# A change to a kernel

A Trainium2 kernel in raw Bass. Each change is traced through the code before it is run; then its result is given, and at the end why.

## The inputs

From the reference program:

~~~python
kernel_name = 'mk_vit_tower_d2_tok_img512_r4_c2bea9'
~~~

The reference program's inputs, by name, type and shape:

~~~text
x: float32 [32, 3, 96, 96]
L0_tok_W_main: float32 [64, 768]
L0_tok_b_main: float32 [64]
L0_tok_W_sx: float32 [16, 768]
L0_tok_b_sx: float32 [16]
L0_tok_W_sy: float32 [16, 768]
L0_tok_b_sy: float32 [16]
L0_tok_ln_g: float32 [128]
L0_tok_ln_b: float32 [128]
L0_attn_Wq: float32 [128, 128]
L0_attn_Wk: float32 [128, 128]
L0_attn_Wv: float32 [128, 128]
L0_attn_Wo: float32 [128, 128]
L0_attn_W1: float32 [512, 128]
L0_attn_b1: float32 [512]
L0_attn_W2: float32 [128, 512]
L0_attn_b2: float32 [128]
L0_attn_g1: float32 [128]
L0_attn_be1: float32 [128]
L0_attn_g2: float32 [128]
L0_attn_be2: float32 [128]
L0_ffn_W1: float32 [128, 128]
L0_ffn_b1: float32 [128]
L0_ffn_W2: float32 [128, 128]
L0_ffn_b2: float32 [128]
L1_attn_K1_w: float32 [128, 128]
L1_attn_K1_b: float32 [128]
L1_attn_Q1_w: float32 [128, 128]
L1_attn_K2_w: float32 [128, 128]
L1_attn_K2_b: float32 [128]
L1_attn_Q2_w: float32 [128, 128]
L1_attn_V_w: float32 [128, 128]
L1_attn_lambda_q1: float32 [8, 1]
L1_attn_lambda_k1: float32 [8, 1]
L1_attn_lambda_q2: float32 [8, 1]
L1_attn_lambda_k2: float32 [8, 1]
L1_attn_gn_w: float32 [128]
L1_attn_gn_b: float32 [128]
L1_attn_out_w: float32 [128, 128]
L1_attn_out_b: float32 [128]
L1_ffn_ln1_g: float32 [128]
L1_ffn_ln1_b: float32 [128]
L1_ffn_wq: float32 [128, 128]
L1_ffn_wk: float32 [128, 128]
L1_ffn_wv: float32 [128, 128]
L1_ffn_wo: float32 [128, 128]
L1_ffn_ln2_g: float32 [128]
L1_ffn_ln2_b: float32 [128]
L1_ffn_wr: float32 [128, 64]
L1_ffn_w1: float32 [64, 128, 512]
L1_ffn_b1: float32 [64, 512]
L1_ffn_w2: float32 [64, 512, 128]
L1_ffn_b2: float32 [64, 128]
~~~

## The kernel

This version passes the check below. Parts that the changes do not touch are left out, as marked.

~~~python
from contextlib import ExitStack
import numpy as np
import concourse.bass as bass
from concourse import mybir
ALU = mybir.AluOpType
ACT = mybir.ActivationFunctionType
F32 = mybir.dt.float32
BF16 = mybir.dt.bfloat16
U32 = mybir.dt.uint32
AX_X = mybir.AxisListType.X
D = 128
H = 8
HD = D // H
QUADS = 4
IMG = 32
CH, PX, GRID = 3, 16, 6
SEQ = GRID * GRID
T = IMG * SEQ
NB = 4
IB = IMG // NB
TB = T // NB
TP = 96
TPB = TB // TP
NT = T // TP
PAIRS = IB // 2
HALF = 64
SROWS = HALF + SEQ
F0 = 512
FC = F0 // D
E, FF = 64, 512
CAP = 2 * (T * 2 // E)
SLOTS = E * CAP
ST = SLOTS // D
XW = D + 2
RING = 11
CHUNKS = (2, 6, 8, 8, 8, 8, 8, 8, 8)
NX = 4
NY = 8
LAG = 2
PART = 64
HEAD_WARM = 12
PACE = 3
WORK = 17088
WARM = 10
EPS = 1e-5
NOWHERE = 1.0e6
GSIZE = D // 4 * SEQ
CONST = {}
_at = 0
for _name, _n in (("ident", D), ("swap", D), ("order", D), ("group", D), ("parity", 2), ("cos", SEQ), ("sin", SEQ),
                  ("iota_e", E), ("before", TP), ("ones", TP), ("ids", 2 * NT)):
    CONST[_name] = (_at, _n)
    _at += _n
CONST_COLS = _at
BLOCKS = {}
_at = 0
for _name, _n in (("tok", 6), ("L0_attn_Wq", 1), ("L0_attn_Wq_rot", 1), ("L0_attn_Wk", 1), ("L0_attn_Wk_rot", 1),
                  ("L0_attn_Wv", 1), ("L0_attn_Wo", 1), ("L0_attn_W1", FC), ("L0_attn_W2", FC),
                  ("L0_ffn_W1", 1), ("L0_ffn_W2", 1), ("L1_attn_Q1_w", 1), ("L1_attn_K1_w", 1), ("L1_attn_Q2_w", 1),
                  ("L1_attn_K2_w", 1), ("L1_attn_V_w", 1), ("L1_attn_out_w", 1), ("L1_ffn_wq", 1), ("L1_ffn_wk", 1),
                  ("L1_ffn_wv", 1), ("L1_ffn_wo", 1)):
    BLOCKS[_name] = (_at, _n)
    _at += _n
NBLOCKS = _at
ROWS = ["L0_tok_ln_g", "L0_tok_ln_b", "L0_attn_g1", "L0_attn_be1", "L0_attn_b2", "L0_attn_g2", "L0_attn_be2",
        "L0_ffn_b2", "L1_attn_out_b", "L1_ffn_ln2_g", "L1_ffn_ln2_b"]
COLS = ["L0_attn_g1", "L0_attn_be1", "L0_ffn_b1", "L1_attn_K1_b", "L1_attn_K2_b", "L1_attn_gn_w", "L1_attn_gn_b",
        "L1_ffn_ln1_g", "L1_ffn_ln1_b", "L1_ffn_ln2_g", "L1_ffn_ln2_b"]
NCOLS = len(COLS) + FC + 1
LAMBDAS = ["L1_attn_lambda_q1", "L1_attn_lambda_k1", "L1_attn_lambda_q2", "L1_attn_lambda_k2"]
def constants():
    c = np.zeros((D, CONST_COLS), np.float32)
    def put(name, value):
        a, n = CONST[name]
        value = np.asarray(value, np.float32)
        c[:value.shape[0], a:a + n] = value
    put("ident", np.eye(D))
    f = np.arange(D)
    q, r = f // 32, f % 32
    partner = np.where(r < 16, f ^ 32, -1)
    swap = np.zeros((D, D))
    swap[partner[r < 16], f[r < 16]] = 1
    put("swap", swap)
    order = np.zeros((D, D))
    order[f, np.where(r < 16, 64 + 16 * q + r, 16 * q + r - 16)] = 1
    put("order", order)
    put("group", (f[:, None] // 32 == f[None, :] // 32))
    put("parity", np.stack([(f // HD) % 2 == 0, (f // HD) % 2 == 1], 1))
    half = HD // 2
    inv = (np.float32(1.0) / np.float32(10000.0) ** (np.arange(0, HD, 2, dtype=np.float32) / np.float32(HD)))
    angle = (np.arange(SEQ, dtype=np.float32)[:, None] * inv.astype(np.float32)[None, :]).astype(np.float32)
    d = f % HD
    put("cos", np.cos(angle)[:, d % half].T)
    put("sin", (np.sin(angle)[:, d % half] * np.where(d < half, -1.0, 1.0)).T)
    put("iota_e", np.tile(np.arange(E), (D, 1)))
    t = np.arange(TP)
    put("before", t[:, None] < t[None, :])
    put("ones", np.ones((D, TP)))
    ids = np.zeros((TP, NT, 2))
    n = np.arange(NT)[None, :]
    for k in range(2):
        ids[:, :, k] = 2 * ((n // TPB * TP + t[:, None]) * TPB + n % TPB) + k
    put("ids", ids.reshape(TP, -1))
    return c
def packed(ins):
    put = {"const": constants()}
    x = ins["x"].reshape(NB, IB, CH, GRID, PX, GRID, PX).transpose(2, 4, 6, 0, 1, 3, 5)
    put["patches"] = x.reshape(6, D, NB, TB).transpose(1, 2, 0, 3)
    hp = PX // 2
    w = np.zeros((QUADS, 2, PX, CH, PX, PX), ins["x"].dtype)
# ... lines 111 to 124 left out
    put["weights"] = np.concatenate([blocks[name].reshape(-1, D, D) for name in BLOCKS]).transpose(1, 0, 2)
    bias = np.stack([np.stack([ins["L0_tok_b_sx" if q < 2 else "L0_tok_b_sy"], ins["L0_tok_b_main"][PX * q:PX * q + PX]])
                     for q in range(QUADS)]).reshape(1, D)
    put["cols"] = np.concatenate([ins[name].reshape(1, D) for name in COLS] + [ins["L0_attn_b1"].reshape(FC, D), bias]).T
# ... lines 129 to 136 left out
ORDERS_FOUND = {
# ... lines 138 to 250 left out
def plan(engine):
    return [tuple((w.split(":")[0], int(w.split(":")[1]))) for w in ORDERS_FOUND[engine].split()]
ENGINES = ("pe", "act", "dve", "pool")
SOFT = ("rope_scores", "dif_scores", "dif_scores2", "moe_scores")
JOBS = {"tok_z": 1, "tok_shift": 1, "tok_turn": 1,
# ... lines 256 to 260 left out
def build(nc, ins, out):
    ORDER = {engine: plan(engine) for engine in ENGINES}
# ... lines 263 to 275 left out
    def counts(engine, steps):
        found, total = {}, 0
        for stage, b in ORDER[engine]:
            if stage in steps:
                total += steps[stage]
                found[stage, b] = total
        return found
    def by_part(engine, names):
        return {(s.split("_")[0], b): n for (s, b), n in counts(engine, dict.fromkeys(names, 1)).items()}
# ... lines 285 to 299 left out
    with ctx:
        def sb(name, shape, dt=F32):
            return ctx.enter_context(nc.sbuf_tensor(name, shape, dt))
        def sem(name):
            return ctx.enter_context(nc.semaphore(name))
        SC = PAIRS * 2 * SEQ
        scores = ctx.enter_context(nc.psum_tensor("scores", [D, QUADS, 512], F32))
        banks = [ctx.enter_context(nc.psum_tensor(f"bank{i}", [D, 512], F32)) for i in range(4)]
        bank_full = [sem(f"bank{i}_full") for i in range(4)]
        ring = sb("ring", [D, RING, 1024])
        cst = sb("cst", [D, CONST_COLS])
        def const(name, rows=D):
            a, n = CONST[name]
            return cst[0:rows, a:a + n]
        work = sb("work", [D, WORK])
        class Share:
            def __init__(self):
                self.at = 0
            def take(self, shape, dt=F32):
                n = int(np.prod(shape))
                a = work[:, self.at:self.at + n]
                self.at += n
                assert self.at <= WORK, self.at
                names = "abcdef"[:len(shape)]
                return a.rearrange(f"p ({' '.join(names)}) -> p {' '.join(names)}", **dict(zip(names, shape)))
# ... lines 325 to 341 left out
        xrows = third.take([E, XW])
        xe = third.take([NX, CAP])
        hT = third.take([NX, FC, CAP])
        ys = third.take([NY, D])
        gmT = third.take([NB, TB])[0:E]
        yT = third.take([NX, CAP])
# ... lines 348 to 393 left out
        xslot = nc.dram_tensor("slot_rows", [SLOTS, XW], F32, kind="Internal").ap()
        ytok = nc.dram_tensor("expert_rows", [2 * T, D], F32, kind="Internal").ap()
# ... lines 396 to 403 left out
        S = {n: sem(n) for n in names}
# ... lines 405 to 411 left out
        def bank(job):
            n = job_number[job]
            return banks[n % 4]
        def fill(pe, job):
            n = job_number[job]
            if n >= 4:
                name, count = taken(jobs[n - 4])
                pe.wait_ge(S[name], count)
            return banks[n % 4]
        def filled(job):
            return bank_full[job_number[job] % 4]
        def read(eng, job):
            n = job_number[job]
            eng.wait_ge(bank_full[n % 4], n // 4 + 1)
            return banks[n % 4]
# ... lines 427 to 449 left out
            def __init__(self, eng, s):
                self.eng, self.s, self.n = eng, s, 0
            def step(self, ins):
                ins.then_inc(self.s, 1)
                self.n += 1
            def link(self, ins):
                self.step(ins)
                self.eng.wait_ge(self.s, self.n)
            def settle(self):
                self.eng.wait_ge(self.s, self.n)
        def block_of(name, i=0):
            return wT[:, BLOCKS[name][0] + i, :]
        def row(name):
            return rows[:, ROWS.index(name), :].unsqueeze(1).broadcast_to([TP, TPB, D])
        def col(name):
            i = COLS.index(name)
            return cols[:, i:i + 1]
        def tiles(t, b):
            return t[:, TPB * b:TPB * b + TPB, :]
        def x_of(stage, b):
            return xT[:, 1 if stage.startswith("mix") else 0, b % 2, :]
        def grid(ap):
            return ap.rearrange("p (i r c) -> p i r c", r=GRID, c=GRID)
        def back_of(b):
            return ring[0:TP, b, 0:TPB * 2 * D].rearrange("p (n c) -> p n c", n=TPB)
        block = ctx.enter_context(nc.Block())
        @block.sync
        def _(sp):
# ... lines 478 to 480 left out
            sp.dma_start(cols[:, :], ins["cols"]).then_inc(S["cols_in"], 16)
            sp.dma_start(cst[:, :], ins["const"]).then_inc(S["const_in"], 16)
            for b in range(1, NB):
                sp.dma_start(patchT[:, b, :, :], ins["patches"][:, b, :, :]).then_inc(x_in[b], 16)
# ... lines 485 to 502 left out
            for c in range(len(CHUNKS)):
                at = slice(chunk_at[c], chunk_at[c + 1])
                sp.dma_start(xrows[0:CAP, at, :], xslot.rearrange("(s e) c -> s e c", e=E)[:, at, :]).then_inc(rows_here[c], 16)
            for e in range(RING, E):
                s = e % RING
                sp.wait_ge(S["y_full"], e - RING + 1)
                sp.dma_start(ring[:, s, :], ins["experts"][e]).then_inc(w_here[s], 16)
            sp.wait_ge(S["ys_ready"], E)
            for i in range(NY):
                sp.wait_ge(ys_gone[i], 16 * (E // NY))
            for b in range(NB):
                sp.dma_start(back_of(b).rearrange("p n c -> p (n c)"), ytok.rearrange("(b p m) c -> b p (m c)", b=NB, p=TP)[b]
                             ).then_inc(back_in[b], 16)
            for b in range(NB):
                sp.wait_ge(S["final_ready"], b + 1)
                sp.dma_start(out.rearrange("i s c -> (i s) c").rearrange("(n p) c -> p n c", p=TP)[:, TPB * b:TPB * b + TPB, :],
                             tiles(res, b)).then_inc(S["stored"], 16)
            sp.wait_ge(S["stored"], 16 * NB)
        @block.gpsimd
        def _(pool):
# ... lines 523 to 530 left out
            pool.wait_ge(S["const_in"], 16)
            pool.tensor_copy(before16[:, :], const("before", TP)).then_inc(S["before_made"], 1)
            def rsqrt(stage, b, twice=False):
                pool.wait_ge(S["var"], var_of[stage, b])
# ... lines 535 to 542 left out
                if not twice:
                    pool.tensor_tensor(n, n, r, ALU.mult).then_inc(S["rstd_ready"], 1)
                    return
                st.step(pool.tensor_tensor(n, n, r, ALU.mult))
# ... lines 547 to 550 left out
            for stage, b in ORDER["pool"]:
# ... lines 552 to 567 left out
                if stage == "tok_norm_a" and b == NB - 1:
                    pool.wait_ge(S["z_biased"], NB)
                    pool.memset(probs[:, :, :, :, :, SEQ:HALF], 0.0).then_inc(S["probs_pads"], 1)
                if stage == "src_norm_a" and b == NB - 1:
                    pool.wait_ge(x_in[NB - 1], 16)
                    st.link(pool.memset(mid[:, :, :], 0.0))
                    for k in range(2):
                        pool.dma_start(ytok.rearrange("(k p n) c -> k p (n c)", k=2, p=TP)[k], mid[:, :, :].rearrange("p n c -> p (n c)")
                                       ).then_inc(S["zero_in"], 16)
                if stage == "tok_norm_b":
                    pool.wait_ge(S["normed"], normed_count["tok", b])
                    if b == 0:
                        pool.wait_ge(S["rows_in"], 16)
                    st.link(pool.tensor_tensor(tiles(h, b), tiles(h, b), row("L0_tok_ln_g"), ALU.mult))
                    pool.tensor_tensor(tiles(h, b), tiles(h, b), row("L0_tok_ln_b"), ALU.add).then_inc(S["h_norm"], 1)
                if stage == "x2_norm_b":
                    pool.wait_ge(S["normed"], normed_count["x2", b])
                    st.link(pool.tensor_tensor(tiles(norm, b), tiles(norm, b), row("L0_attn_g2"), ALU.mult))
                    pool.tensor_tensor(tiles(norm, b), tiles(norm, b), row("L0_attn_be2"), ALU.add).then_inc(S["x2_ready"], 1)
                if stage == "rt_gate" and b < NB - 1:
                    pool.wait_ge(S["picked"], b + 1)
                    pool.wait_ge(S["run_ready"], b + 1)
# ... lines 590 to 596 left out
                if stage == "rt_count":
                    t = slice(TPB * b, TPB * b + TPB)
                    if b >= 2:
                        pool.wait_ge(slots_sent[b - 2], 16 * 2 * TPB)
                    st.link(pool.tensor_copy(xrow[:, b % 2, :, :, D], const("ids", TP).rearrange("p (n k) -> p n k", k=2)[:, t, :]))
                    pool.wait_ge(S["rows_doubled"], b + 1)
                    if b == 0:
# ... lines 604 to 606 left out
                    for n in range(TPB):
                        for k in range(2):
                            pool.indirect_dma_start(out=xslot[:, :], out_offset=bass.IndirectOffsetOnAxis(ap=flat_u[:, TPB * b + n, k:k + 1], axis=0),
                                                    in_=xrow[:, b % 2, n, k, :], in_offset=None, bounds_check=SLOTS - 1, oob_is_err=False
                                                    ).then_inc(slots_sent[b] if b < NB - 1 else last_sent[2 * n + k], 16)
                if stage == "rope_qk":
                    pool.wait_ge(S["rot_parts"], 4 * b + 2)
# ... lines 614 to 616 left out
                if stage == "gn_rstd":
                    pool.wait_ge(S["gn_back"], b + 1)
                    im = slice(IB * b, IB * b + IB)
                    st.link(pool.tensor_scalar(gn_s[:, 3, im], gn_s[:, 3, im], EPS, None, ALU.add))
                    st.link(pool.tensor_tensor(gn_s[:, 3, im], gn_s[:, 3, im], minus_half[:, 0:1].broadcast_to([D, IB]), ALU.pow))
                    pool.tensor_scalar(gn_s[:, 3, im], gn_s[:, 3, im], col("L1_attn_gn_w"), 0.0, ALU.mult, ALU.add
                                       ).then_inc(S["gn_ready"], 1)
                if stage == "x1_affine":
# ... lines 625 to 628 left out
                    pool.wait_ge(S["normed"], normed_count["x1", b])
                    st.link(pool.tensor_tensor(tiles(mid, b), tiles(norm, b), row("L0_attn_g1"), ALU.mult))
                    pool.tensor_tensor(tiles(mid, b), tiles(mid, b), row("L0_attn_be1"), ALU.add).then_inc(S["affine_ready"], 1)
            for e in range(E):
                pool.wait_ge(S["put_ready"], chunk_of[e] + 1)
                pool.wait_ge(S["ys_ready"], e + 1)
                pool.indirect_dma_start(out=ytok[:, :], out_offset=bass.IndirectOffsetOnAxis(ap=put_u[:, e:e + 1], axis=0),
                                        in_=ys[0:CAP, e % NY, :], in_offset=None, bounds_check=2 * T - 1, oob_is_err=False
                                        ).then_inc(ys_gone[e % NY], 16)
        @block.tensor
        def _(pe):
            def mm(o, a, b, start=True, stop=True):
                return nc.tensor.matmul(o, a, b, start=start, stop=stop)
            def turn(stage, b):
                job = (stage, b, 0)
                o = fill(pe, job)
                pe.wait_ge(S["normed"], normed_count[stage.split("_")[0], b])
                for i in range(TPB):
                    source = {"src_turn": src[:, TPB * b + i, :], "rt_turn": xrow[:, b % 2, i, 0, 0:D]}.get(stage, norm[:, TPB * b + i, :])
                    last = nc.tensor.transpose(o[:, TP * i:TP * i + TP], source, const("ident")[0:TP, 0:TP])
                last.then_inc(filled(job), 1)
            def features(job, w, b, n=None):
                o = fill(pe, job)
                x = x_of(job[0], b) if job[0] in ("net_in", "mix_in") else xTp[:, b % 2, 0:IB, 0:SEQ]
                mm(o[:, 0:TB], w, x).then_inc(filled(job), 1)
            def tokens(job, lhs, rhs_list, width=D, open_=False):
                o = banks[job_number[job] % 4] if open_ else fill(pe, job)
                for i in range(TPB):
                    for k, rhs in enumerate(rhs_list):
                        last = mm(o[0:TP, width * i:width * i + width], lhs(k, i), rhs, start=(k == 0 and not open_),
                                  stop=(k == len(rhs_list) - 1 and (i == TPB - 1 or not open_)))
                last.then_inc(filled(job), 1)
            def biased(job, name):
                o = fill(pe, job)
                pe.wait_ge(S["rows_in"], 16)
                mm(o[0:TP, 0:TPB * D], const("ones")[0:1, :], rows[0:1, ROWS.index(name), :].unsqueeze(1).broadcast_to([1, TPB, D]),
                   start=True, stop=False)
            def values(stage, b, w):
                part = {"rope_v": "src", "dif_v": "dif", "moe_v": "moe"}[stage]
                pe.wait_ge(S["x_turned"], turned_count[part, b])
                for half in range(2):
                    job = (stage, b, half)
                    o = fill(pe, job)
                    for i in range(IB // 2):
                        at = IB // 2 * half + i
                        last = mm(o[:, D * i:D * i + D], xTp[:, b % 2, at:at + 2, :].rearrange("p i s -> p (i s)"), w)
                    last.then_inc(filled(job), 1)
            def score(stage, b, s):
                n = soft_n[stage, b]
                if n >= 1:
                    pe.wait_ge(S["exp_in"], n)
                else:
                    pe.wait_ge(S["scores_zero"], 1)
                for p in range(PAIRS):
                    for a in range(2):
                        t = SEQ * (2 * p + a)
                        for q in range(QUADS):
                            last = mm(scores[HALF * a:HALF * a + SEQ, q, 2 * SEQ * p:2 * SEQ * (p + 1)],
                                      qT[32 * q:32 * q + 32, b % 2, s, t:t + SEQ], kM[32 * q:32 * q + 32, b % 2, s, :, t:t + SEQ])
                last.then_inc(S["s_full"], 1)
            def flip(stage, b):
                name = stage.split("_")[0]
                n = flip_n[name + str(b)]
                if name == "dif":
                    pe.wait_ge(S["mixed"], b + 1)
                else:
                    pe.wait_ge(S["probs_ready"], probs_count[name + "_sums", b])
                if n == 0:
                    pe.wait_ge(S["probs_pads"], 1)
                for p in range(PAIRS):
                    job = (stage, b, p)
                    o = fill(pe, job)
                    for q in range(QUADS):
                        last = nc.tensor.transpose(o[:, SROWS * q:SROWS * (q + 1)],
                                                   probs[0:SROWS, n % 2, q, p, :, :].rearrange("p a k -> p (a k)"),
                                                   const("ident")[0:SROWS, 0:SROWS])
                    last.then_inc(filled(job), 1)
            def weigh(stage, b):
# ... lines 707 to 720 left out
            for _ in range(WARM):
                mm(banks[3][:, 0:D], idle[:, :], idle[:, :])
            for stage, b in ORDER["pe"]:
                def ctx_tile(k, i):
                    return ctxT[:, TB * b + TP * i:TB * b + TP * i + TP]
                if stage == "tok_z":
                    if b == 0:
                        pe.wait_ge(S["patch_weights_in"], 16)
                        pe.wait_ge(S["first_patches_in"], 16)
                    else:
                        pe.wait_ge(x_in[b], 16)
                    job = (stage, b, 0)
# ... lines 733 to 738 left out
                elif stage == "tok_shift":
# ... lines 740 to 743 left out
                    o = fill(pe, job)
                    mm(o[:, 0:TB], const("swap"), zraw[:, TB * b:TB * b + TB]).then_inc(filled(job), 1)
                elif stage == "tok_turn":
                    pe.wait_ge(S["tok_added"], b + 1)
                    tokens((stage, b, 0), lambda k, i: tokT[:, TB * b + TP * i:TB * b + TP * i + TP], [const("order")])
                elif stage in ("src_turn", "x1_turn", "mix_turn", "dif_turn", "moe_turn", "rt_turn"):
                    turn(stage, b)
# ... lines 751 to 769 left out
                elif stage in ("rope_out", "moe_out"):
                    pe.wait_ge(S["ctx_ready"], ctx_count[stage.replace("out", "pv"), b])
                    tokens((stage, b, 0), ctx_tile, [block_of("L0_attn_Wo") if stage == "rope_out" else block_of("L1_ffn_wo")])
                elif stage == "net_in":
                    pe.wait_ge(S["x_turned"], turned_count["x1", b])
# ... lines 775 to 800 left out
                elif stage == "gn_sum":
                    job = (stage, b, 0)
                    o = fill(pe, job)
                    pe.wait_ge(S["gn_stat"], gn_n[stage, b])
                    mm(o[:, 0:IB], const("group"), gn_s[:, 0, IB * b:IB * b + IB]).then_inc(filled(job), 1)
                elif stage == "gn_var":
                    job = (stage, b, 0)
                    o = fill(pe, job)
                    pe.wait_ge(S["gn_stat"], gn_n[stage, b])
                    mm(o[:, 0:IB], const("group"), gn_s[:, 2, IB * b:IB * b + IB]).then_inc(filled(job), 1)
                elif stage == "dif_out":
                    biased((stage, b, 0), "L1_attn_out_b")
# ... lines 813 to 815 left out
                    pe.wait_ge(S["x_turned"], turned_count["moe", b])
                    for j in range(2):
                        features((stage, b, j), block_of(("L1_ffn_wq", "L1_ffn_wk")[j]), b)
                elif stage == "moe_v":
                    values(stage, b, block_of("L1_ffn_wv"))
                elif stage == "moe_scores":
                    pe.wait_ge(S["q_ready"], q_count["moe_qk", b])
                    pe.wait_ge(S["k_ready"], k_count["moe_qk", b])
                    score(stage, b, 0)
                elif stage == "rt_logits":
                    if b == 0:
                        pe.wait_ge(S["late_in"], 48)
                        pe.wait_ge(S["before_made"], 1)
                    pe.wait_ge(S["x_turned"], turned_count["rt", b])
                    tokens((stage, b, 0), lambda k, i: x_of(stage, b)[:, TP * i:TP * i + TP], [wr[:, :]], width=E)
                elif stage == "rt_count":
                    pe.wait_ge(S["picked"], b + 1)
                    pe.wait_ge(S["run_ready"], b + 1)
                    job = (stage, b, 0)
                    o = fill(pe, job)
                    for i in range(TPB):
                        to = o[0:TP, E * i:E * i + E]
                        mm(to, before16[:, :], oh_both[:, TPB * b + i, :], start=True, stop=False)
                        for j in range(i):
                            mm(to, ones16[:, :], oh_both[:, TPB * b + j, :], start=False, stop=False)
                        last = mm(to, ones16[:, :], run[:, b, :], start=False, stop=True)
                    last.then_inc(filled(job), 1)
            def bias_turn(b):
                pe.wait_ge(S["gm_ready"], b + 1)
                if b >= 1:
                    pe.wait_ge(S["gmT_ready"], b)
                for i in range(TPB):
                    last = nc.tensor.transpose(scores[0:E, 3, TP * i:TP * i + TP], gm[:, TPB * b + i, :], const("ident")[0:TP, 0:TP])
                last.then_inc(S["gm_turned"], 1)
            def bias(b, o):
                pe.wait_ge(S["gmT_ready"], b + 1)
                for i in range(TPB):
                    last = mm(o[0:TP, D * i:D * i + D], gmT[:, b, TP * i:TP * i + TP], b2nat[:, :])
                last.then_inc(S["bias_full"], 1)
            def x_turn(e):
                pe.wait_ge(rows_here[chunk_of[e]], 16)
                if e >= 2:
                    pe.wait_ge(S["xe_ready"], e - 1)
                nc.tensor.transpose(banks[2 + e % 2][:, 0:CAP], xrows[0:CAP, e, 0:D], const("ident")[0:CAP, 0:CAP]
                                    ).then_inc(bank_full[2 + e % 2], 1)
            def stay_awake(n):
                for _ in range(n):
                    mm(scores[:, 0, 0:D], wT[:, 0, :], wT[:, 1, :])
            pe.wait_ge(S["exp_in"], len(soft_n))
            for b in range(4):
                jobs_left = [n for n in range(len(jobs)) if n % 4 == b]
                name, count = taken(jobs[jobs_left[-1]])
                pe.wait_ge(S[name], count)
            bias_turn(0)
            bias_turn(1)
            bias(0, banks[0])
            bias_turn(2)
            bias(1, banks[1])
            bias_turn(3)
            bias(2, scores[:, 2, :])
            bias(3, scores[:, 3, :])
            for n in range(2 * TPB):
                pe.wait_ge(last_sent[n], 16)
                stay_awake(PACE)
            stay_awake(HEAD_WARM)
            def y_turn(g):
                pe.wait_ge(S["yT_ready"], g + 1)
                if g >= 2:
                    pe.wait_ge(S["ys_ready"], g - 1)
                nc.tensor.transpose(banks[g % 2][0:CAP, D:2 * D], yT[:, g % NX, :], const("ident")).then_inc(S["y_turned"], 1)
            x_turn(0)
            x_turn(1)
            for e in range(E + LAG + 1):
                if e + 2 < E:
                    x_turn(e + 2)
                f = e - LAG
                if f >= 1:
                    y_turn(f - 1)
                if e < E:
                    pe.wait_ge(S["xe_ready"], e + 1)
                    pe.wait_ge(w_here[e % RING], 16 * (e // RING + 1))
                    if e == 2:
                        pe.wait_ge(S["bias_added"], 3)
                    if e >= 3:
                        pe.wait_ge(S["h_full"], e - 2)
                    for c in range(FC):
                        for u in range(0, D, PART):
                            last = mm(scores[u:u + PART, e % 3, CAP * c:CAP * c + CAP], ring[:, e % RING, D * c + u:D * c + u + PART],
                                      xe[:, e % NX, :])
                    last.then_inc(S["h_in"], 1)
                if 0 <= f < E:
                    pe.wait_ge(S["h_full"], f + 1)
                    pe.wait_ge(S["bias_added"], min(f + 1, 2))
                    if f >= 2:
                        pe.wait_ge(S["yT_ready"], f - 1)
                    for c in range(FC):
                        for u in range(0, D, PART):
                            last = mm(banks[f % 2][u:u + PART, 0:CAP], ring[:, f % RING, FF + D * c + u:FF + D * c + u + PART],
                                      hT[:, f % NX, c, :], start=(c == 0), stop=(c == FC - 1))
                    last.then_inc(S["y_full"], 1)
        @block.scalar
        def _(act):
            def go(o, i, f=ACT.Copy, **kw):
                return nc.scalar.activation(o, i, f, **kw)
            act.wait_ge(S["idle_made"], 1)
            go(sm[0:1, 0, 0:1], idle[0:1, 0:1], ACT.Exp)
            for stage, b in ORDER["act"]:
                name = stage.split("_")[0]
                tok = slice(TB * b, TB * b + TB)
                if stage == "rope_v" and b == NB - 1:
                    act.wait_ge(S["lam_ready"], 1)
                    go(lambdas[:, 0:2, :], lambdas[:, 0:2, :], ACT.Exp).then_inc(S["lam_ready"], 1)
                if stage == "tok_z":
                    if b == 0:
                        act.wait_ge(S["cols_in"], 16)
                    job = (stage, b, 0)
                    o = read(act, job)
                    go(zraw[:, tok], o[:, 0:TB]).then_inc(S["z_raw"], 1)
                    go(tokT[:, tok], o[:, 0:TB], ACT.Identity, bias=tok_bias[:, 0:1]).then_inc(S["z_biased"], 1)
                elif stage == "tok_turn":
                    o = read(act, (stage, b, 0))
                    go(tiles(h, b), o[0:TP, 0:TPB * D].rearrange("p (n c) -> p n c", c=D)).then_inc(S["tok_back"], 1)
                elif stage.endswith("_norm_b"):
# ... lines 939 to 943 left out
                    for g in range(TPB * b, TPB * b + TPB):
                        to = xrow[:, b % 2, g - TPB * b, 0, 0:D] if name == "rt" else dst[:, g, :]
                        last = go(to, source[:, g, :], ACT.Identity, scale=rstd[:, g, 0:1], bias=rstd[:, g, 2:3])
                    if name == "moe":
# ... lines 948 to 952 left out
                elif stage in ("src_turn", "mix_turn", "dif_turn"):
                    job = (stage, b, 0)
                    o = read(act, job)
                    dst, again, u = x_of(stage, b), None, o[:, 0:TB]
                    if stage != "mix_turn":
                        dst, again, u = xTp[:, b % 2, 0:IB, 0:SEQ], xTp[:, b % 2, IB, 0:SEQ], u.rearrange("p (i s) -> p i s", s=SEQ)
# ... lines 959 to 973 left out
                elif stage == "rope_qk":
                    act.wait_ge(S["k_full"], b + 1)
                    for a in range(2):
                        go(kM[:, b % 2, 0, a, :], kT[:, b % 2, :], ACT.Identity, scale=const("parity")[:, a:a + 1]).then_inc(S["k_ready"], 1)
                elif stage in ("rope_v", "dif_v", "moe_v"):
                    if stage == "rope_v" and b == 0:
                        act.wait_ge(S["v_pads"], 1)
                    for half in range(2):
# ... lines 982 to 984 left out
                        for a in range(2):
                            r = slice(HALF * a, HALF * a + HALF)
                            v5 = vd[r, b % 2, :, :].rearrange("p i (q a d) -> p i q a d", q=QUADS, a=2)[:, :, :, a, :]
                            o5 = o[r, :].rearrange("p (i q a d) -> p i q a d", i=IB // 2, q=QUADS, a=2)[:, :, :, a, :]
                            n = IB // 2 - (1 if a and half else 0)
                            ins_ = go(v5[:, i0 + a:i0 + a + n], o5[:, 0:n])
                            if a and half:
                                ins_ = go(v5[:, 0], o5[:, n])
                            ins_.then_inc(S["v_ready"], 1)
                elif stage in ("dif_qk", "moe_qk"):
                    if stage == "dif_qk" and b == 0:
                        act.wait_ge(S["mask_ready"], 4)
                    for j in range(JOBS[stage]):
# ... lines 998 to 1000 left out
                        if j % 2 == 0:
                            ins_ = go(qT[:, b % 2, s, :], o[:, 0:TB])
                            ins_.then_inc(S["q_ready"], 1)
                        else:
                            for a in range(2):
                                if stage == "dif_qk":
                                    ins_ = go(kM[:, b % 2, s, a, :], o[:, 0:TB], ACT.Identity, scale=const("parity")[:, a:a + 1],
                                              bias=masked_bias[:, s, a:a + 1])
                                else:
                                    ins_ = go(kM[:, b % 2, s, a, :], o[:, 0:TB], ACT.Identity, scale=const("parity")[:, a:a + 1])
                                ins_.then_inc(S["k_ready"], 1)
                elif stage in ("rope_scores", "dif_scores", "dif_scores2", "moe_scores"):
# ... lines 1013 to 1016 left out
                elif stage in ("rope_flip", "dif_flip", "moe_flip"):
                    for p in range(PAIRS):
                        job = (stage, b, p)
                        o = read(act, job)
                        both = bass.AP(o[:, :].tensor, o[:, :].offset, [list(o[:, :].ap[0]), [SROWS, QUADS], [HALF, 2], [1, SEQ]])
                        go(pT[:, flip_n[name + str(b)] % 2, :, p, :, :], both).then_inc(S["pT_ready"], 1)
                elif stage in ("rope_pv", "dif_pv", "moe_pv"):
# ... lines 1024 to 1049 left out
            for e in range(E):
                if e >= NX:
                    act.wait_ge(S["y_full"], e - NX + 1)
                act.wait_ge(S["h_in"], e + 1)
                for c in range(FC):
                    ins_ = go(hT[:, e % NX, c, :], scores[:, e % 3, CAP * c:CAP * c + CAP], ACT.Gelu_apprx_tanh, bias=b1T[:, c, e:e + 1])
                ins_.then_inc(S["h_full"], 1)
        @block.vector
        def _(dve):
            v = nc.vector
            st = Steps(dve, S["dve_step"])
            v.memset(idle[:, :], 1.0).then_inc(S["idle_made"], 1)
            v.memset(scores[:, :, :], 0.0).then_inc(S["scores_zero"], 1)
            moments_n = 0
            def moments(b, source):
                nonlocal moments_n
                if moments_n >= 2:
                    dve.wait_ge(S["var"], moments_n - 1)
                u = moments_n % 2
                moments_n += 1
                for i in range(TPB):
                    st.step(v.bn_stats(stats[:, u, i, :], source(i)))
                st.settle()
                for i in range(TPB):
                    last = v.bn_aggr(mv[:, TPB * b + i, :], stats[:, u, i, :])
                return last
            def of(t, b):
                return lambda i: t[:, TPB * b + i, :]
            softs = list(soft_n)
            for stage, b in ORDER["dve"]:
# ... lines 1080 to 1083 left out
                if stage == "tok_norm_a" and b == 1:
                    dve.wait_ge(S["lambdas_in"], 16)
                    st.link(v.tensor_tensor(lambdas[:, 0, :], lambdas[:, 0, :], lambdas[:, 1, :], ALU.mult))
                    v.tensor_tensor(lambdas[:, 1, :], lambdas[:, 2, :], lambdas[:, 3, :], ALU.mult).then_inc(S["lam_ready"], 1)
                if stage == "tok_shift":
                    job = (stage, b, 0)
# ... lines 1090 to 1106 left out
                elif stage == "rope_qk":
# ... lines 1108 to 1110 left out
                    for n in range(2):
                        for dst, table, j in ((rot_a, "cos", 2 * n), (rot_b, "sin", 2 * n + 1)):
                            job = (stage, b, j)
                            o = read(dve, job)
                            v.tensor_tensor(dst[:, n, :].rearrange("p (i s) -> p i s", s=SEQ), o[:, 0:TB].rearrange("p (i s) -> p i s", s=SEQ),
                                            const(table).unsqueeze(1).broadcast_to([D, IB, SEQ]), ALU.mult).then_inc(S["rot_parts"], 1)
                elif stage in ("rope_scores", "dif_scores", "dif_scores2", "moe_scores"):
                    if stage == "dif_scores" and b == 0:
                        dve.wait_ge(S["lam_ready"], 2)
                        st.link(v.tensor_tensor(lam[:, :], lambdas[:, 0, :], lambdas[:, 1, :], ALU.subtract))
                        st.link(v.tensor_scalar(lam[:, :], lam[:, :], 0.2, None, ALU.add))
                    n = soft_n[stage, b]
                    u = n % 2
                    dve.wait_ge(S["s_full"], n + 1)
                    sc = scores[0:SROWS, :, 0:SC].rearrange("p q (a k) -> p q a k", k=SEQ)
                    m3 = mx[:, u, :].rearrange("p (q a) -> p q a", q=QUADS)
                    st.link(v.tensor_reduce(m3, sc, AX_X, ALU.max))
                    if n >= 2:
                        last_stage, last_b = softs[n - 2]
                        if last_stage.startswith("dif"):
                            dve.wait_ge(S["mixed"], last_b + 1)
                        else:
                            dve.wait_ge(S["probs_ready"], probs_count[last_stage.replace("scores", "sums"), last_b])
                    e4 = ex[0:SROWS, u, :, :].rearrange("p q (a k) -> p q a k", k=SEQ)
                    v.tensor_tensor(e4, sc, m3.unsqueeze(3).broadcast_to([SROWS, QUADS, 2 * PAIRS, SEQ]), ALU.subtract
                                    ).then_inc(S["exp_in"], 1)
                elif stage in ("rope_sums", "dif_sums", "dif_sums2", "moe_sums"):
                    n = soft_n[stage.replace("sums", "scores"), b]
                    u = n % 2
                    dve.wait_ge(S["exp_done"], n + 1)
# ... lines 1141 to 1143 left out
                    if stage == "dif_sums2":
                        st.link(v.reciprocal(s3, s3))
                        s4 = sm[:, u, :].rearrange("p (q i a) -> p q i a", q=QUADS, a=2)
                        l4 = lam[:, :].rearrange("p (q a) -> p q a", a=2).unsqueeze(2).broadcast_to([SROWS, QUADS, PAIRS, 2])
                        v.tensor_tensor(s4, s4, l4, ALU.mult).then_inc(S["sums_ready"], 1)
                    else:
                        v.reciprocal(s3, s3).then_inc(S["sums_ready"], 1)
                    dve.wait_ge(S["sums_ready"], n + 1)
                    f = flip_n[name + str(b)]
                    if stage[:3] != "dif" and f >= 2:
                        dve.wait_ge(S["pT_ready"], PAIRS * (f - 1))
                    to = e4 if stage[:3] == "dif" else probs[0:SROWS, f % 2, :, :, :, 0:SEQ].rearrange("p q a b k -> p q (a b) k")
                    v.tensor_tensor(to, e4, s3.unsqueeze(3).broadcast_to([SROWS, QUADS, 2 * PAIRS, SEQ]), ALU.mult
                                    ).then_inc(S["map_scaled" if stage[:3] == "dif" else "probs_ready"], 1)
                elif stage == "dif_mix":
                    f = flip_n["dif" + str(b)]
# ... lines 1160 to 1183 left out
                elif stage == "gn_sum":
                    dve.wait_ge(S["ctx_ready"], NB + b + 1)
                    v.tensor_reduce(gn_s[:, 0, im], ctxT[:, tok].rearrange("p (i s) -> p i s", s=SEQ), AX_X, ALU.add
                                    ).then_inc(S["gn_stat"], 1)
                elif stage == "gn_center":
                    c3 = ctxT[:, tok].rearrange("p (i s) -> p i s", s=SEQ)
                    o = read(dve, ("gn_sum", b, 0))
                    v.tensor_scalar(gn_s[:, 1, im], o[:, 0:IB], 1.0 / GSIZE, None, ALU.mult).then_inc(S["gn_mean_back"], 1)
                    dve.wait_ge(S["gn_mean_back"], b + 1)
                    v.tensor_tensor(c3, c3, gn_s[:, 1, im].unsqueeze(2).broadcast_to([D, IB, SEQ]), ALU.subtract
# ... lines 1194 to 1198 left out
                elif stage == "gn_rstd":
                    o = read(dve, ("gn_var", b, 0))
                    v.tensor_scalar(gn_s[:, 3, im], o[:, 0:IB], 1.0 / GSIZE, None, ALU.mult).then_inc(S["gn_back"], 1)
                elif stage == "gn_apply":
                    dve.wait_ge(S["gn_ready"], b + 1)
                    c3 = ctxT[:, tok].rearrange("p (i s) -> p i s", s=SEQ)
                    v.tensor_tensor(c3, c3, gn_s[:, 3, im].unsqueeze(2).broadcast_to([D, IB, SEQ]), ALU.mult
                                    ).then_inc(S["gn_scaled"], 1)
                elif stage == "rt_logits":
# ... lines 1208 to 1215 left out
                    st.link(v.tensor_copy(top_f[:, t, :], top_i[:, t, 0:2]))
                    st.link(v.tensor_tensor(oh[:, t, :, :], const("iota_e", TP).unsqueeze(1).unsqueeze(1).broadcast_to([TP, TPB, 2, E]),
                                            top_f[:, t, :].unsqueeze(3).broadcast_to([TP, TPB, 2, E]), ALU.is_equal))
                    v.tensor_tensor(oh_both[:, t, :], oh[:, t, 0, :], oh[:, t, 1, :], ALU.add).then_inc(S["picked"], 1)
                elif stage == "rt_gate":
                    dve.wait_ge(S["gate_exp"], b + 1)
                    st.link(v.tensor_scalar(gate[:, t, 3], gate[:, t, 2], 1.0, None, ALU.add))
                    st.link(v.reciprocal(gate[:, t, 0], gate[:, t, 3]))
                    st.link(v.tensor_tensor(gate[:, t, 1], gate[:, t, 2], gate[:, t, 0], ALU.mult))
                    if b >= 2:
                        dve.wait_ge(slots_sent[b - 2], 16 * 2 * TPB)
                    v.tensor_copy(xrow[:, b % 2, :, :, D + 1], gate[:, t, 0:2]).then_inc(S["gate_in"], 1)
                elif stage == "rt_count":
                    o = read(dve, (stage, b, 0))
                    cnt = o[0:TP, 0:TPB * E].rearrange("p (n e) -> p n e", e=E).unsqueeze(2).broadcast_to([TP, TPB, 2, E])
                    st.link(v.tensor_tensor(cum[:, :, :, :], cnt, oh[:, t, :, :], ALU.mult))
                    v.tensor_reduce(pos[:, t, :], cum[:, :, :, :], AX_X, ALU.add).then_inc(S["placed"], 1)
                    dve.wait_ge(S["placed"], b + 1)
                    v.scalar_tensor_tensor(flat_u[:, t, :], pos[:, t, :], float(E), top_f[:, t, :], ALU.mult, ALU.add
                                           ).then_inc(S["slot_ready"], 1)
                    dve.wait_ge(S["gate_in"], b + 1)
                    st.link(v.scalar_tensor_tensor(kept_gate[:, t, :], pos[:, t, :], float(CAP), gate[:, t, 0:2], ALU.is_lt, ALU.mult))
                    st.link(v.tensor_tensor(oh[:, t, :, :], oh[:, t, :, :], kept_gate[:, t, :].unsqueeze(3).broadcast_to([TP, TPB, 2, E]), ALU.mult))
                    v.tensor_tensor(gm[:, t, :], oh[:, t, 0, :], oh[:, t, 1, :], ALU.add).then_inc(S["gm_ready"], 1)
            def bias_in(b):
                dve.wait_ge(S["gm_turned"], b + 1)
                v.tensor_copy(gmT[:, b, :], scores[0:E, 3, 0:TB]).then_inc(S["gmT_ready"], 1)
            def bias_add(b, o):
                t = slice(TPB * b, TPB * b + TPB)
                dve.wait_ge(S["h_summed"], b + 1)
                dve.wait_ge(S["bias_full"], b + 1)
                v.tensor_tensor(h[:, t, :], o[0:TP, 0:TPB * D].rearrange("p (n c) -> p n c", c=D), h[:, t, :], ALU.add
                                ).then_inc(S["bias_added"], 1)
            def x_in_place(e):
                if e >= NX:
                    dve.wait_ge(S["h_in"], e - NX + 1)
                i = 2 + e % 2
                dve.wait_ge(bank_full[i], len([n for n in range(len(jobs)) if n % 4 == i]) + e // 2 + 1)
                v.tensor_scalar(xe[:, e % NX, :], banks[i][:, 0:CAP], col("L1_ffn_ln2_g"), col("L1_ffn_ln2_b"), ALU.mult, ALU.add
                                ).then_inc(S["xe_ready"], 1)
            for b in range(NB):
                bias_in(b)
            for b in range(NB):
                dve.wait_ge(S["out_added"], out_count["moe_out", b])
                v.tensor_tensor(tiles(h, b), tiles(h, b), tiles(src, b), ALU.add).then_inc(S["h_summed"], 1)
            bias_add(0, banks[0])
            bias_add(1, banks[1])
            bias_add(2, scores[:, 2, :])
            bias_add(3, scores[:, 3, :])
            x_in_place(0)
            x_in_place(1)
            for e in range(E + LAG + 1):
                if e + 2 < E:
                    x_in_place(e + 2)
                if e < E and e == chunk_at[chunk_of[e]]:
                    at = slice(e, chunk_at[chunk_of[e] + 1])
                    dve.wait_ge(rows_here[chunk_of[e]], 16)
                    v.tensor_copy(put_u[:, at], xrows[0:CAP, at, D]).then_inc(S["put_ready"], 1)
                g = e - LAG - 1
                if g >= 0:
                    if g >= NY:
                        dve.wait_ge(ys_gone[g % NY], 16 * (g // NY))
                    dve.wait_ge(S["y_turned"], g + 1)
                    v.tensor_scalar(ys[0:CAP, g % NY, :], banks[g % 2][0:CAP, D:2 * D], xrows[0:CAP, g, D + 1:D + 2], None, ALU.mult
                                    ).then_inc(S["ys_ready"], 1)
                f = e - LAG
                if 0 <= f < E:
                    dve.wait_ge(S["y_full"], f + 1)
                    if f >= NX:
                        dve.wait_ge(S["y_turned"], f - NX + 1)
                    v.tensor_copy(yT[:, f % NX, :], banks[f % 2][:, 0:CAP]).then_inc(S["yT_ready"], 1)
            for b in range(NB):
                t = slice(TPB * b, TPB * b + TPB)
                dve.wait_ge(S["bias_added"], b + 1)
                dve.wait_ge(back_in[b], 16)
                y = back_of(b)
                st.link(v.tensor_tensor(res[:, t, :], h[:, t, :], y[:, :, 0:D], ALU.add))
                v.tensor_tensor(res[:, t, :], res[:, t, :], y[:, :, D:2 * D], ALU.add).then_inc(S["final_ready"], 1)
def kernel(**inputs):
    import numpy as _np
    import concourse.bacc as _bacc
    from concourse import mybir as _mybir
    from concourse.bass_utils import run_bass_kernel_spmd as _run
    nc = _bacc.Bacc("TRN2", target_bir_lowering=False, num_devices=1)
    arrays, args = {}, {}
    for name, value in packed({name: _np.asarray(a) for name, a in inputs.items()}).items():
        a = _np.ascontiguousarray(value)
        arrays[f"in_{name}"] = a
        args[name] = nc.dram_tensor(f"in_{name}", a.shape, _mybir.dt.from_np(a.dtype), kind="ExternalInput").ap()
    out = nc.dram_tensor("out_0", (IMG, SEQ, D), F32, kind="ExternalOutput").ap()
    build(nc, args, out)
    r = _run(nc, [arrays], core_ids=[0])
    return r.results[0]["out_0"]
~~~

## The check

Each version is built for the chip and then run in the instruction-level simulator with its race detector on. The run must end, and the outputs must be finite and agree with the reference within bounds. A version can fail by a data race, a semaphore race, a deadlock, NaN or inf, wrong values, a read of memory that it has not written, or a refusal by the build. The simulator fills memory that was never written with NaN and refuses most reads of bytes that still belong to an earlier tile. The race detector takes semaphore waits and drains, with what follows from them, as order. Queue order serves between TensorE's matmuls and transposes, except in the row-tile case below; on another engine it does not order a compute instruction's write after an earlier compute instruction's read, whatever the distance. It also counts as data races, when nothing orders them, two engines on one PSUM bank and 32-partition quadrant, reads included; two matmuls from different row tiles of one tiling mode into one bank and quadrant; and two Pool instructions in which different Q7 cores both read or both write the same 16 partitions, the cores being counted from each operand's start partition. A wait on an engine's compute instruction covers its earlier compute instructions. Most reads of SBUF or PSUM bytes last written under another tensor's name are refused, padding included.

## Change 1, to the kernel above

~~~diff
--- before.py
+++ after.py
@@ -37,6 +37,7 @@
 NX = 4
 NY = 8
 LAG = 2
+YLAG = 2
 PART = 64
 HEAD_WARM = 12
 PACE = 3
@@ -858,6 +859,13 @@
                     pe.wait_ge(S["xe_ready"], e - 1)
                 nc.tensor.transpose(banks[2 + e % 2][:, 0:CAP], xrows[0:CAP, e, 0:D], const("ident")[0:CAP, 0:CAP]
                                     ).then_inc(bank_full[2 + e % 2], 1)
+            def y_turn(g):
+                pe.wait_ge(S["yT_ready"], g + 1)
+                if g == 0:
+                    pe.wait_ge(S["bias_added"], NB)
+                else:
+                    pe.wait_ge(S["ys_ready"], g)
+                nc.tensor.transpose(scores[0:CAP, 3, 0:D], yT[:, g % NX, :], const("ident")).then_inc(S["y_turned"], 1)
             def stay_awake(n):
                 for _ in range(n):
                     mm(scores[:, 0, 0:D], wT[:, 0, :], wT[:, 1, :])
@@ -878,19 +886,14 @@
                 pe.wait_ge(last_sent[n], 16)
                 stay_awake(PACE)
             stay_awake(HEAD_WARM)
-            def y_turn(g):
-                pe.wait_ge(S["yT_ready"], g + 1)
-                if g >= 2:
-                    pe.wait_ge(S["ys_ready"], g - 1)
-                nc.tensor.transpose(banks[g % 2][0:CAP, D:2 * D], yT[:, g % NX, :], const("ident")).then_inc(S["y_turned"], 1)
             x_turn(0)
             x_turn(1)
-            for e in range(E + LAG + 1):
+            for e in range(E + LAG + YLAG):
                 if e + 2 < E:
                     x_turn(e + 2)
                 f = e - LAG
-                if f >= 1:
-                    y_turn(f - 1)
+                if f >= YLAG:
+                    y_turn(f - YLAG)
                 if e < E:
                     pe.wait_ge(S["xe_ready"], e + 1)
                     pe.wait_ge(w_here[e % RING], 16 * (e // RING + 1))
@@ -1264,19 +1267,19 @@
             bias_add(3, scores[:, 3, :])
             x_in_place(0)
             x_in_place(1)
-            for e in range(E + LAG + 1):
+            for e in range(E + LAG + YLAG):
                 if e + 2 < E:
                     x_in_place(e + 2)
                 if e < E and e == chunk_at[chunk_of[e]]:
                     at = slice(e, chunk_at[chunk_of[e] + 1])
                     dve.wait_ge(rows_here[chunk_of[e]], 16)
                     v.tensor_copy(put_u[:, at], xrows[0:CAP, at, D]).then_inc(S["put_ready"], 1)
-                g = e - LAG - 1
+                g = e - LAG - YLAG
                 if g >= 0:
                     if g >= NY:
                         dve.wait_ge(ys_gone[g % NY], 16 * (g // NY))
                     dve.wait_ge(S["y_turned"], g + 1)
-                    v.tensor_scalar(ys[0:CAP, g % NY, :], banks[g % 2][0:CAP, D:2 * D], xrows[0:CAP, g, D + 1:D + 2], None, ALU.mult
+                    v.tensor_scalar(ys[0:CAP, g % NY, :], scores[0:CAP, 3, 0:D], xrows[0:CAP, g, D + 1:D + 2], None, ALU.mult
                                     ).then_inc(S["ys_ready"], 1)
                 f = e - LAG
                 if 0 <= f < E:
~~~

### Trace

1. The diff, hunk by hunk.
- Hunk 1 adds `YLAG = 2`.
- Hunk 2 defines a new `y_turn(g)`. It writes `scores[0:CAP, 3, 0:D]`, waits `yT_ready >= g + 1`, then `bias_added >= NB` for g = 0 or `ys_ready >= g` otherwise, and increments `y_turned`.
- Hunk 3 removes the old `y_turn`, which wrote `banks[g % 2][0:CAP, D:2 * D]` and waited `yT_ready >= g + 1` and `ys_ready >= g - 1`. The TensorE loop becomes `range(E + LAG + YLAG)` and calls `y_turn(f - YLAG)` for `f >= YLAG`.
- Hunk 4 gives the VectorE loop the same range, sets `g = e - LAG - YLAG`, and makes the `ys` scaling read `scores[0:CAP, 3, 0:D]`.

2. Numbers. T = 32·36 = 1152 and CAP = 2·(2304 // 64) = 72. Both loops run e = 0..67. On TensorE `y_turn(e - 4)` runs for e = 4..67, so g = 0..63. On VectorE g = e − 4 also covers 0..63. `y_turned` and `ys_ready` both reach 64, which meets `sp.wait_ge(S["ys_ready"], E)` and the Pool loop's `ys_ready >= e + 1`. In the two last trips e and f are out of range and only the y work runs.

3. Legality. `scores` is `[D, QUADS, 512]` fp32, so index 3 is a row of 2 KiB, one bank. The output is 72 partitions by 128 fp32 columns from partition 0, and the input `yT[:, g % NX, :]` is [128, 72], as before. VectorE's `tensor_scalar` has one PSUM tensor input and an SBUF pointer scalar. The bytes read are written under the name `scores` by the `y_turn` transpose. No new allocation is made.

4. Earlier users of scores bank 3. Can the first new transpose meet one of them?
- `bias_turn` writes it and `bias_in` reads it on VectorE. `bias(3, scores[:, 3, :])` waits `gmT_ready >= 4` before overwriting.
- `bias_add(3, scores[:, 3, :])` is the last VectorE read, and it brings `bias_added` to 4. `y_turn(0)` waits `bias_added >= NB` = 4, and that wait also covers VectorE's earlier reads.
- `bias(3)` itself finished before `bias_add(3)`, through `bias_full >= 4`.
- In the expert loop the matmuls and ScalarE's Gelu use `scores[.., e % 3, ..]`, banks 0 to 2, and `stay_awake` uses bank 0.

Bank 3 therefore has only TensorE and VectorE in the loop, and the handover is closed by the `bias_added` wait.

5. The single buffer in bank 3. The write of g = 1 waits `ys_ready >= 1`, the completion of the read of g = 0. For g = 30 the value is 30, and for g = 63 it is 63, in each case the read of g − 1. The read waits `y_turned >= g + 1`, attached to the transpose itself. Writes and reads alternate strictly, so the two engines are never on the bank together. Each of the two semaphores has one incrementing engine.

6. Waits that went with the old block. In the old code the matmuls into `banks[f % 2][u:u + PART, 0:CAP]` shared a bank with the y transposes and the `ys` reads. Now banks 0 and 1 hold only those matmuls and the `yT` copy. The matmuls of f wait `yT_ready >= f - 1`, the copy of f − 2 out of the same bank, and for f = 0, 1 `bias_added >= 1, 2`. The copy waits `y_full >= f + 1`. Did the old `y_turn(f - 1)` supply an order through `yT_ready >= f` that the new `yT_ready >= f - 1` lacks?
- The stronger wait covered VectorE up to the copy of f − 1 in trip e − 1. The weaker one covers it up to the end of trip e − 2.
- TensorE trip e writes `banks[2 + e % 2]` after `xe_ready >= e + 1`, the read of x_in_place(e) from that bank.
- It writes `scores[e % 3]` after `h_full >= e - 2`, the Gelu of e − 3, and at e = 2 after `bias_added >= 3`.
- It writes `banks[f % 2]` after its own wait.

Each write carries its own wait, and nothing rested on the stronger one.

7. The `yT` ring, NX = 4. The copy into slot `f % 4` waits `y_turned >= f - NX + 1`, the transpose of f − 4 that read the slot. For f = 4 that is `y_turned >= 1`, and the same VectorE trip (e = 6) has already waited `y_turned >= 3` for g = 2. The transpose of g reads after `yT_ready >= g + 1`. Both directions hold with two trips of lag in four slots.

8. Deadlock? The trips are followed on both queues.
- TensorE e = 4: `x_turn(6)` needs `xe_ready >= 5`, from VectorE trip 2. `y_turn(0)` needs `yT_ready >= 1`, the end of VectorE trip 2, which needs `y_full >= 1` from TensorE trip 2.
- VectorE e = 4: `x_in_place(6)` needs `h_in >= 3` and `x_turn(6)`. The g = 0 step needs `y_turned >= 1` from TensorE trip 4. The copy f = 2 needs `y_full >= 3` from TensorE trip 4, whose matmuls need `h_full >= 3` and `yT_ready >= 1`.
- TensorE e = 5: `y_turn(1)` needs `ys_ready >= 1` (VectorE trip 4) and `yT_ready >= 2` (trip 3).
- In general TensorE trip e waits on VectorE trips up to e − 1, and VectorE trip e waits on TensorE trip e.
- ScalarE expert e needs `h_in >= e + 1` and `y_full >= e - 3`, the latter from TensorE trip e − 2.
- At e = 67, `y_turn(63)` needs `yT_ready >= 64` (VectorE trip 65) and `ys_ready >= 63` (trip 66).

All of these point backwards. For g ≥ 8 VectorE waits `ys_gone[g % 8] >= 16 * (g // 8)`, the Pool scatter of g − 8, which needs `ys_ready >= g - 7` and a `put_ready` from an earlier VectorE trip. The weight loads wait `y_full >= e - RING + 1`, from TensorE trip e − 9. No cycle forms.

9. Neighbours and the DMA side. On TensorE the new transpose sits between `x_turn(e + 2)` in bank 2 or 3 of `banks` and the matmuls into `scores[e % 3]`, all different banks with full 128-row contraction for the transpose. The Trainium skill, "PSUM — Partial Sum Buffer", states that a first matmul clears written-bits only in its own bank, so no open accumulation in `banks[f % 2]` is touched. The `back_of(b)` loads into `ring` wait `ys_ready >= 64`, which follows `y_turn(63)`, `yT_ready >= 64` and `y_full >= 64`, so all weight reads are over. The wait on `ys_gone[i]` at 16·(g // 8) precedes the next `ys_ready` that releases a further scatter on that semaphore, so one DMA is in flight per slot.

10. Values. Transpose g holds expert g's rows, scaled by `xrows[0:CAP, g, D + 1:D + 2]` into slot `g % NY`, with the same g on both engines. `rows_here` for that chunk was waited on in VectorE at the chunk's first trip. `taken` is partly left out; it serves the waits before the bias phase, which the change does not touch.

11. Weighing. No fault was found in counts, banks, legality or wait order. The riskiest new access is the transpose into the single buffer `scores[0:CAP, 3, 0:D]`. It is closed by `pe.wait_ge(S["bias_added"], NB)` for g = 0 and `pe.wait_ge(S["ys_ready"], g)` afterwards, and its read by `dve.wait_ge(S["y_turned"], g + 1)`. The version is expected to pass.

Verdict before the run: it passes the check (chance of passing: 93 in 100).

### Result

The version passed the check. It also gave the right result on a Trainium2 chip.

## Why change 1 passed

A near version failed with a data race:

~~~text
PsumBankConflict: PSUM bank conflict (core 0): DVE READ(bank0) and the earlier PE WRITE(bank0) both use PSUM bank 4, partitions 0-31, and nothing orders them: the earlier instruction is PE instruction #1647 and engine DVE is only synchronized with PE instructions through #1636.
Prior Instruction I-3159 :  PE Matmult out=[dt.float32@bank0_set:[[512, 64], [1, 72]]] in=[dt.float32@work_set+9256:[[17088, 128], [1, 72]], dt.float32@ring_set+2688:[[11264, 128], [1, 64]]] start_tensor_calc=False stop_tensor_calc=False tile_size=(128, 64) tile_position=(0, 0) 
[cut]
~~~

From that version to this one:

~~~diff
--- before.py
+++ after.py
@@ -860,4 +860,11 @@
                 nc.tensor.transpose(banks[2 + e % 2][:, 0:CAP], xrows[0:CAP, e, 0:D], const("ident")[0:CAP, 0:CAP]
                                     ).then_inc(bank_full[2 + e % 2], 1)
+            def y_turn(g):
+                pe.wait_ge(S["yT_ready"], g + 1)
+                if g == 0:
+                    pe.wait_ge(S["bias_added"], NB)
+                else:
+                    pe.wait_ge(S["ys_ready"], g)
+                nc.tensor.transpose(scores[0:CAP, 3, 0:D], yT[:, g % NX, :], const("ident")).then_inc(S["y_turned"], 1)
             def stay_awake(n):
                 for _ in range(n):
@@ -880,9 +887,4 @@
                 stay_awake(PACE)
             stay_awake(HEAD_WARM)
-            def y_turn(g):
-                pe.wait_ge(S["yT_ready"], g + 1)
-                if g >= 2:
-                    pe.wait_ge(S["ys_ready"], g - 1)
-                nc.tensor.transpose(banks[g % 2][0:CAP, D:2 * D], yT[:, g % NX, :], const("ident")).then_inc(S["y_turned"], 1)
             x_turn(0)
             x_turn(1)
@@ -1278,5 +1280,5 @@
                         dve.wait_ge(ys_gone[g % NY], 16 * (g // NY))
                     dve.wait_ge(S["y_turned"], g + 1)
-                    v.tensor_scalar(ys[0:CAP, g % NY, :], banks[g % 2][0:CAP, D:2 * D], xrows[0:CAP, g, D + 1:D + 2], None, ALU.mult
+                    v.tensor_scalar(ys[0:CAP, g % NY, :], scores[0:CAP, 3, 0:D], xrows[0:CAP, g, D + 1:D + 2], None, ALU.mult
                                     ).then_inc(S["ys_ready"], 1)
                 f = e - LAG
~~~

The risk lay in `YLAG = 2` with two alternating banks. TensorE trip e issues `y_turn(e - 4)` and then the matmuls of f = e − 2 into `banks[f % 2]`. With the old destination `banks[g % 2][0:CAP, D:2 * D]`, g and g + 2 share a bank. Of TensorE's semaphores, VectorE's `ys` read of g waits only for `y_turned >= g + 1`, and the matmuls of g + 2 wait `yT_ready >= f - 1`, neither of which orders the pair.

The near version's message fits: a DVE read of `bank0` against a matmul of 64 partitions by 72 columns into `bank0`. Its ring offset 2688 = 2·1024 + 512 + 128 is slot 2 in the second weights, so the writer is a `banks[f % 2]` matmul of an even f. The `yT` copies are ordered against those matmuls by `y_full` and `yT_ready`, which leaves the `ys` read of g = f − 2. The message and the Trainium skill, "PSUM — Partial Sum Buffer", agree on the rule: two engines on one bank and quadrant collide even on disjoint columns.

In the original kernel the matmuls after `y_turn(g)` were those of g + 1, in the other bank, and those of g + 2 came after `y_turn(g + 1)` had waited `yT_ready >= g + 2`, which covers the read of g.

Here the transpose goes to `scores[0:CAP, 3, 0:D]`, which no expert matmul uses (`e % 3`). `pe.wait_ge(S["bias_added"], NB)` and `pe.wait_ge(S["ys_ready"], g)` order the writes, and `dve.wait_ge(S["y_turned"], g + 1)` orders the reads.

The trace in hindsight. Steps 4 to 6 decided it: bank 3 of `scores` is handed over by `bias_added >= NB`, alternates through `ys_ready >= g` and `y_turned >= g + 1`, and banks 0 and 1 keep only the matmuls and the `yT` copy. Step 6 noted the old sharing but did not work out that g and g + 2 would collide there under the longer lag, which the near version's run shows. Its words that nothing rested on the stronger wait hold for the new layout only: in the old one the order of the `ys` read of g before the matmuls of g + 2 rested on it. Step 10 named the left-out `taken`, and its statement about `rows_here` rested on the left-out `chunk_of` and `chunk_at` lines. The pass settles the deadlock question of step 8.

To carry over. When a pipeline lag changes on a stage that shares alternating PSUM banks with another stage, recompute which indices land in the same bank in one trip. Then find the wait that orders the VectorE read against the TensorE writes issued next, even on disjoint columns.
